# A change to a kernel

A Trainium2 kernel in Tile. Each change is traced through the code before it is run; then its result is given, and at the end why.

## The inputs

From the reference program:

~~~python
kernel_name = 'mk_perceiver_d1_seqx_r2_02f293'
~~~

The reference program's inputs, by name, type and shape:

~~~text
x: float32 [16, 64, 512]
ctx_768: float32 [16, 512, 384]
L0_xattn_Wq: float32 [512, 512]
L0_xattn_Wk: float32 [384, 512]
L0_xattn_Wv: float32 [384, 512]
L0_xattn_Wo: float32 [512, 512]
L0_xattn_bo: float32 [512]
L0_attn_Wq: float32 [512, 512]
L0_attn_Wk: float32 [512, 512]
L0_attn_Wv: float32 [512, 512]
L0_attn_Wf: float32 [16, 512]
L0_attn_Wg1: float32 [32, 512]
L0_attn_Wg2: float32 [512, 32]
L0_attn_ln_w: float32 [512]
L0_attn_Wo: float32 [512, 512]
L0_ffn_gate_w: float32 [512, 8]
L0_ffn_w1: float32 [8, 512, 2048]
L0_ffn_b1: float32 [8, 2048]
L0_ffn_w2: float32 [8, 2048, 512]
L0_ffn_b2: float32 [8, 512]
~~~

## The kernel

This version passes the check below. Parts that the changes do not touch are left out, as marked.

~~~python
import math
from contextlib import ExitStack
import concourse.bass as bass
import concourse.tile as tile
from concourse import mybir
from concourse.masks import make_identity, make_upper_triangular
from concourse._compat import with_exitstack
F32 = mybir.dt.float32
F32R = mybir.dt.float32r
I32 = mybir.dt.int32
U32 = mybir.dt.uint32
BF16 = mybir.dt.bfloat16
AF = mybir.ActivationFunctionType
ALU = mybir.AluOpType
AX = mybir.AxisListType
PSUM = bass.MemoryType.PSUM
DRAM = bass.MemoryType.DRAM
P = 128
NB, NQ, D = 16, 64, 512
NL, DC = 512, 384
NH, HD = 8, 64
T = NB * NQ
NT = T // P
KD = D // P
KC = DC // P
KL = NL // P
EPS = 1e-5
NE, NF = 8, 2048
CAPS = [336, 304, 288, 272, 264, 256, 256, 256]
NOVER = -(-(T - min(CAPS)) // P)
SE = T + P
RING = 17
RAW = 6
S4 = 23
S2 = 11
NPAD = 2
LEAD = 1
FAR = float(1 << 20)
def f32(ap):
    return ap.bitcast(F32)
@with_exitstack
def block(
    ctx: ExitStack,
    tc: tile.TileContext,
    x, ctxT, ctxN, wq, wk, wv, wo, bo,
    gq, gk, gv, wgf, wg2, lnw, go,
    gate, w1, w2, b12,
    out,
):
    nc = tc.nc
    const = ctx.enter_context(tc.tile_pool(name="const", bufs=1))
    dram = ctx.enter_context(tc.tile_pool(name="dram", bufs=1, space=DRAM))
    small = ctx.enter_context(tc.tile_pool(name="small", bufs=3))
    ident = const.tile([P, P], F32, tag="ident", name="ident")
    make_identity(nc, ident)
    mhalf = const.tile([P, 1], F32, tag="mhalf", name="mhalf")
    nc.gpsimd.memset(mhalf, -0.5)
    def lo_of(lo, src, hi, eng=None):
        (eng or nc.vector).tensor_tensor(lo, src, f32(hi), ALU.subtract)
    def mm3(ps, sh, sl, mh, ml, first, last):
        nc.tensor.matmul(ps, sh, mh, start=first, stop=False)
        nc.tensor.matmul(ps, sh, ml, start=False, stop=False)
        nc.tensor.matmul(ps, sl, mh, start=False, stop=last)
    def layernorm(dst, src, eps, key):
        st = small.tile([P, 6], F32, tag="ln_st", name=f"ln_st_{key}")
        nc.vector.bn_stats(st, src)
        mv = small.tile([P, 2], F32, tag="ln_mv", name=f"ln_mv_{key}")
        nc.vector.bn_aggr(mv, st)
        rs = small.tile([P, 1], F32, tag="ln_rs", name=f"ln_rs_{key}")
        nc.gpsimd.tensor_scalar(rs, mv[:, 1:2], eps, None, ALU.add)
        nc.gpsimd.tensor_tensor(rs, rs, mhalf, ALU.pow)
        nc.vector.tensor_scalar(dst, src, mv[:, 0:1], rs, ALU.subtract, ALU.mult)
    iotap = const.tile([P, 2], F32, tag="iotap", name="iotap")
    nc.gpsimd.iota(iotap, pattern=[[0, 2]], base=0, channel_multiplier=1, allow_small_or_imprecise_dtypes=True)
    iota8 = const.tile([P, NE], F32, tag="iota8", name="iota8")
    nc.gpsimd.iota(iota8, pattern=[[1, NE]], base=0, channel_multiplier=0, allow_small_or_imprecise_dtypes=True)
    estart = const.tile([P, NE], F32, tag="estart", name="estart")
    nc.gpsimd.tensor_scalar(estart, iota8, float(SE), None, ALU.mult)
    tri = const.tile([P, P], BF16, tag="tri", name="tri")
    make_upper_triangular(nc, tri, val=1.0, diag=False)
    ones = const.tile([P, P], BF16, tag="ones", name="ones")
    nc.gpsimd.memset(ones, 1.0)
    run = const.tile([P, NE], BF16, tag="run", name="run")
    nc.gpsimd.memset(run, 0.0)
    euler = const.tile([P, 1], F32, tag="euler", name="euler")
    nc.gpsimd.memset(euler, math.e)
    cap = const.tile([P, 64], F32, tag="cap", name="cap")
# ... lines 88 to 92 left out
    reset = const.tile([16, 2, 64], F32, tag="reset", name="reset")
    nc.gpsimd.memset(reset, 1.0)
    nc.gpsimd.memset(reset[:, :, 0:1], 0.0)
    lw = const.tile([P, KD], F32, tag="lw", name="lw")
    nc.sync.dma_start(lw, lnw)
    a_d = [dram.tile([4, P, KC, 512], F32, tag=f"a_d{g}", name=f"a_d{g}") for g in range(4)]
    xs_d = [dram.tile([P, 2, D], F32, tag=f"xs_d{t}", name=f"xs_d{t}") for t in range(NT)]
    x1_d = [dram.tile([P, D], F32, tag=f"x1_d{t}", name=f"x1_d{t}") for t in range(NT)]
    dc_d = [dram.tile([P, 16, 64], F32, tag=f"dc_d{t}", name=f"dc_d{t}") for t in range(NT)]
    g_d = [dram.tile([96, P], F32, tag=f"g_d{t}", name=f"g_d{t}") for t in range(NT)]
    f_d = [dram.tile([2, 16, 64], F32, tag=f"f_d{t}", name=f"f_d{t}") for t in range(NT)]
    xn_d = dram.tile([T, D], F32, tag="xn_d", name="xn_d")
    tab_d = dram.tile([NE * SE, 4], F32, tag="tab_d", name="tab_d")
    main = ctx.enter_context(ExitStack())
    ring = main.enter_context(tc.tile_pool(name="ring", bufs=RING))
    rawp = main.enter_context(tc.tile_pool(name="rawp", bufs=RAW))
    pool4 = main.enter_context(tc.tile_pool(name="pool4", bufs=S4))
    pool2 = main.enter_context(tc.tile_pool(name="pool2", bufs=S2))
    psum = main.enter_context(tc.tile_pool(name="psum", bufs=2, space=PSUM))
    def s4(shape, dt, name):
        return pool4.tile(shape, dt, tag="s4", name=name)
    def s2(shape, dt, name):
        return pool2.tile(shape, dt, tag="s2", name=name)
    def pst(shape, name):
        return psum.tile(shape, F32, tag="t", name=name, bufs=2)
    def psu(shape, name):
        return psum.tile(shape, F32, tag="u", name=name, bufs=2)
    def psw(shape, name):
        return psum.tile(shape, F32, tag="w", name=name, bufs=4)
    turn = [0]
    def split(hi, lo, raw, pool_share=0):
        nc.scalar.copy(hi, raw)
        turn[0] += 1
        on_pool = pool_share and turn[0] % pool_share == 0
        lo_of(lo, raw, hi, nc.gpsimd if on_pool else nc.vector)
    def stream(src, key, n=512, pool_share=0, scale=None):
        c = ring.tile([P, 2, 512], F32R, tag="ring", name=f"c_{key}")
        r = rawp.tile([P, 512], F32, tag="raw", name=f"r_{key}")
        nc.sync.dma_start(r[:, 0:n], src)
        if scale is not None:
            nc.vector.tensor_scalar(r[:, 0:n], r[:, 0:n], scale, None, ALU.mult)
        split(c[:, 0, 0:n], c[:, 1, 0:n], r[:, 0:n], pool_share)
        return c
    gw = const.tile([P, KD, NE], F32, tag="gw", name="gw")
    GT = 256
    NG = T // GT
    def normed(g):
        xs = [s4([P, KD, GT], F32R, f"pxs_{g}_{i}") for i in range(2)]
        for u in range(GT // P):
            t = g * (GT // P) + u
            xt = s2([P, D], F32, f"pxt_{t}")
            nc.sync.dma_start(xt, x[t * P:(t + 1) * P, :])
            layernorm(xt, xt, EPS, f"a{t}")
            pt = pst([P, KD, P], f"ppt_{t}")
            for k in range(KD):
                nc.tensor.transpose(pt[:, k, :], xt[:, k * P:(k + 1) * P], ident)
            cs = slice(u * P, (u + 1) * P)
            nc.scalar.copy(xs[0][:, :, cs], pt)
            lo_of(xs[1][:, :, cs], pt, xs[0][:, :, cs])
        return xs
    def queries(g, xs):
        qd = [s4([P, 4, GT], F32R, f"qd_{g}_{i}") for i in range(2)]
        ql = [s4([64, 4, GT], F32R, f"ql_{g}_{i}") for i in range(2)]
        for j in range(4):
            pq = psu([P, GT], f"pq_{g}_{j}")
            js = slice(j * P, (j + 1) * P)
            for k in range(KD):
                mm3(pq, wqc[k][:, 0, js], wqc[k][:, 1, js], xs[0][:, k, :], xs[1][:, k, :], k == 0, k == KD - 1)
            for u in range(2):
                i, h = j // 2, 2 * (j % 2) + u
                src = pq[64 * u:64 * u + 64, :]
                nc.scalar.mul(qd[i][0:64, h, :], src, 0.125)
                nc.scalar.mul(qd[i][64:128, h, :], src, 0.125)
                nc.vector.scalar_tensor_tensor(
                    ql[i][:, h, :], src, 0.125, f32(qd[i][0:64, h, :]), ALU.mult, ALU.subtract)
        return qd, ql
    def fold(g, qd, ql, chunks=range(KC)):
        nb = GT // NQ
        for c in chunks:
            st = [s4([P, 2, NH, NQ], F32, f"ast_{g}_{c}_{i}") for i in range(2)]
            cs = slice(c * P, (c + 1) * P)
            for h in range(0, NH, 2):
                pa = psw([P, 2, nb, NQ], f"pa_{g}_{c}_{h}")
                for u in range(2):
                    pf = pa[:, u].rearrange("p b q -> p (b q)")
                    i, hh = (h + u) // 4, (h + u) % 4
                    nc.tensor.matmul(pf, stk[h + u][:, cs], qd[i][:, hh, :], start=True, stop=False)
                    nc.tensor.matmul(pf, stk[h + u][0:64, cs], ql[i][:, hh, :], start=False, stop=True)
                for i in range(2):
                    dst = st[i][:, :, h:h + 2, :].rearrange("p b h q -> p h b q")
                    src = pa[:, :, 2 * i:2 * i + 2, :]
                    if i or h == 0:
                        nc.vector.tensor_copy(dst, src)
                    else:
                        nc.scalar.copy(dst, src)
            for i in range(2):
                nc.sync.dma_start(
                    a_d[g][2 * i:2 * i + 2, :, c, :].rearrange("b p f -> p b f"),
                    st[i].rearrange("p b h q -> p b (h q)"))
    xs = [normed(0)]
    wqc = [stream(wq[:, k, :], f"wq{k}") for k in range(KD)]
    stk = []
    for h in range(NH):
        r = rawp.tile([P, 512], F32, tag="raw", name=f"rawk_{h}")
        nc.sync.dma_start(r[:, 0:DC], wk[:, h, :])
        if h % 2 == 0:
            pair = s4([P, 2, DC], F32R, f"stk_{h}")
        w = pair[:, h % 2, :]
        nc.scalar.copy(w, r[:, 0:DC])
        lo_of(w[64:128, :], r[64:128, 0:DC], w[64:128, :])
        stk.append(w)
    qq = []
    for g in range(NG):
        if g + 1 < NG:
            xs.append(normed(g + 1))
        qq.append(queries(g, xs[g]))
        if g > 0:
            fold(g - 1, *qq[g - 1])
    def load(b):
        aa, tt = [], []
        for c in range(KC):
            aa.append(stream(a_d[b // 4][b % 4, :, c, :], f"a{b}_{c}"))
            tt.append(stream(ctxT[b, :, c, :], f"t{b}_{c}"))
        nn = [stream(ctxN[b, :, l, :], f"n{b}_{l}", DC, 1) for l in range(KL)]
        return aa, tt, nn
    def resident(src, n, tag):
        ws = []
        for i in range(n):
            w = s4([P, 2, 512], F32R, f"{tag}_{i}")
            r = rawp.tile([P, 512], F32, tag="raw", name=f"raw_{tag}_{i}")
            nc.sync.dma_start(r, src[:, i, :])
            split(w[:, 0, :], w[:, 1, :], r)
            ws.append(w)
        return ws
    def scores(b, hp, aa, tt):
        pss = psu([P, NL], f"s_{b}_{hp}")
        hs = slice(hp * P, (hp + 1) * P)
        for c in range(KC):
            mm3(pss, aa[c][:, 0, hs], aa[c][:, 1, hs], tt[c][:, 0, :], tt[c][:, 1, :], c == 0, c == KC - 1)
        nm = small.tile([P, 1], F32, tag="nm", name=f"nm_{b}_{hp}")
        nc.vector.tensor_reduce(nm, pss, AX.X, ALU.max, negate=True)
        p = s2([P, NL], F32, f"p_{b}_{hp}")
        sm = small.tile([P, 1], F32, tag="sm", name=f"sm_{b}_{hp}")
        nc.scalar.activation(p, pss, AF.Exp, bias=nm, accum_out=sm)
        ri = small.tile([P, 1], F32, tag="ri", name=f"ri_{b}_{hp}")
        nc.vector.reciprocal(ri, sm)
        nc.vector.tensor_scalar(p, p, ri, None, ALU.mult)
        return p
    def transp(b, hp, p, pt):
        pp = pst([P, KL, P], f"t_{b}_{hp}")
        for l in range(KL):
            nc.tensor.transpose(pp[:, l, :], p[:, l * P:(l + 1) * P], ident)
        hs = slice(hp * P, (hp + 1) * P)
        for i in range(2):
            ls = slice(2 * i, 2 * i + 2)
            nc.scalar.copy(pt[i][0][:, :, hs], pp[:, ls, :])
            lo_of(pt[i][1][:, :, hs], pp[:, ls, :], pt[i][0][:, :, hs])
    def ctx_av(b, c, nn, pt, o):
        po = psw([P, NH, NQ], f"o_{b}_{c}")
        pf = po.rearrange("p h q -> p (h q)")
        cs = slice(c * P, (c + 1) * P)
        for l in range(KL):
            mm3(pf, nn[l][:, 0, cs], nn[l][:, 1, cs], pt[l // 2][0][:, l % 2, :], pt[l // 2][1][:, l % 2, :], l == 0, l == KL - 1)
        nc.scalar.copy(o[0][:, :, b % 2, :], po)
        lo_of(o[1][:, :, b % 2, :], po, o[0][:, :, b % 2, :])
    def value_fold(t, oo):
        at = s4([P, 2, KD, P], F32R, f"at_{t}")
# ... lines 260 to 288 left out
    def spread(t, xn):
        pt = pst([P, KD, P], f"tx1_{t}")
        for k in range(KD):
            nc.tensor.transpose(pt[:, k, :], xn[:, k * P:(k + 1) * P], ident)
        xs = s4([P, 2, KD, P], F32R, f"xs_{t}")
        nc.scalar.copy(xs[:, 0], pt)
        lo_of(xs[:, 1], pt, xs[:, 0])
        nc.sync.dma_start(xs_d[t], f32(xs).rearrange("p i k q -> p i (k q)"))
        return xs
    def decays(t, xs):
# ... lines 299 to 301 left out
        g1 = small.tile([96, P], F32R, tag="g1", name=f"g1_{t}", bufs=2)
# ... lines 303 to 306 left out
        az = small.tile([16, P], F32, tag="az", name=f"az_{t}", bufs=2)
        nc.scalar.activation(az, pf[32:48, :], AF.Abs)
        nc.scalar.activation(az, az, AF.Exp, scale=-1.0)
        nc.scalar.activation(az, az, AF.Ln, bias=1.0)
        nc.vector.scalar_tensor_tensor(az, pf[32:48, :], 0.0, az, ALU.min, ALU.subtract)
        fc = small.tile([16, P], F32, tag="fc", name=f"fc_{t}", bufs=2)
# ... lines 313 to 319 left out
    def decay_matrix(t, fc, fb):
        pft = psw([P, 16], f"pft_{t}")
        nc.tensor.transpose(pft, fc, ident[0:16, 0:16])
        fs = small.tile([P, 16], F32, tag="fs", name=f"fs_{t}")
        nc.vector.tensor_copy(fs, pft)
        nc.vector.tensor_tensor(fb, fb, fs.unsqueeze(2).to_broadcast([P, 16, 64]), ALU.subtract)
        nc.gpsimd.tensor_tensor(fb, fb, cap.unsqueeze(1).to_broadcast([P, 16, 64]), ALU.add)
        nc.scalar.activation(fb, fb, AF.Exp)
        nc.sync.dma_start(dc_d[t], fb)
    nxt = load(0)
    wgs = const.tile([P, 2, KD, 48], F32R, tag="wgs", name="wgs")
    rg = rawp.tile([P, KD, 48], F32, tag="raw", name="raw_wg")
# ... lines 332 to 334 left out
    todo = []
    def later(when, fn):
        todo.append((when, fn))
    def due(when):
        for item in [i for i in todo if i[0] <= when]:
            todo.remove(item)
            item[1]()
    def finish(t, b, oo):
        box = {}
        def put(key, fn):
            def go():
                box[key] = fn()
            return go
        later((b, 1), put("at", lambda: value_fold(t, oo)))
        later((b, 2), put("xn", lambda: project(t, box["at"])))
        later((b, 3), put("xs", lambda: spread(t, box["xn"])))
        later((b + 1, 0), put("f", lambda: decays(t, box["xs"])))
        later((b + 1, 2), put("d", lambda: decay_matrix(t, *box["f"])))
    box = {}
    puts = []
    def sparse_tiles(i, *names):
        for nm in names:
            z = s4([P, 8, 2, 64], F32, f"{nm}{i}")
            nc.vector.memset(z, 0.0)
            pads[nm, i] = z
    def halves(t):
        return [(b, slice(64 * b, 64 * b + 64)) for b in range(2)]
    def front(t):
        def pad(n):
            return pads[n, t % NPAD]
        def fetch():
            xs = s4([P, 2, KD, P], F32R, f"gxs_{t}")
            nc.gpsimd.dma_start(xs.rearrange("p i k q -> p i (k q)"), xs_d[t])
            g1 = small.tile([96, P], F32R, tag="g1", name=f"gg1_{t}", bufs=2)
            nc.gpsimd.dma_start(g1, g_d[t])
            box["xs", t] = xs
            box["g1", t] = g1
        def dense(name):
            xs = box["xs", t]
            pm = psw([P, D], f"p{name}_{t}")
            for k in range(KD):
                w = glw[name][k]
                mm3(pm, xs[:, 0, k, :], xs[:, 1, k, :], w[:, 0, :], w[:, 1, :], k == 0, k == KD - 1)
            return pm
        def keys():
            pk = dense("gk")
            ks = s2([P, D], F32, f"ks_{t}")
            nc.scalar.activation(ks, pk, AF.Silu)
            k2 = s2([P, D], F32, f"k2_{t}")
            nc.vector.tensor_tensor(k2, ks, ks, ALU.mult)
            ss = small.tile([P, 16], F32, tag="ss", name=f"ss_{t}")
            nc.vector.tensor_reduce(ss, k2.rearrange("p (h e) -> p h e", h=16), AX.X, ALU.add)
            nc.vector.tensor_scalar(ss, ss, 1e-24, None, ALU.max)
            nc.gpsimd.tensor_tensor(ss, ss, mhalf.to_broadcast([P, 16]), ALU.pow)
            kp = pad("kp")
            kv = ks.rearrange("p (h e) -> p h e", h=16)
            for b, bs in halves(t):
                nc.vector.tensor_tensor(
                    kp[bs, :, b, :].rearrange("p j (h e) -> p j h e", h=2),
                    kv[bs].rearrange("p (j h) e -> p j h e", h=2),
                    ss[bs].rearrange("p (j h) -> p j h", h=2).unsqueeze(3).to_broadcast([64, 8, 2, 32]), ALU.mult)
        def silu_rows(name, n):
            dst = pad(n)
            pm = dense(name)
            for b, bs in halves(t):
                nc.scalar.activation(dst[bs, :, b, :], pm[bs].rearrange("p (j e) -> p j e", j=8), AF.Silu)
        def gates():
            pg = psw([P, D], f"pg_{t}")
            nc.tensor.matmul(pg, box["g1", t], box["w2s"], start=True, stop=True)
            th = s2([P, 8, 2, 32], F32, f"gth_{t}")
            nc.scalar.activation(th.rearrange("p j h e -> p (j h e)"), pg, AF.Tanh, scale=0.5)
            box["th", t] = th
        return [fetch, keys, lambda: silu_rows("gq", "qp"), lambda: silu_rows("gv", "vp"), gates]
    def middle(t):
        def pad(n):
            return pads[n, t % (2 if n == "qt" else NPAD)]
        def fetch():
            dc = s4([P, 16, 64], F32, f"dc_{t}")
            nc.sync.dma_start(dc, dc_d[t])
            box["dc", t] = dc
        def turn_q():
            qp, qt = pad("qp"), pad("qt")
            for s in range(2):
                pt = pst([P, 4, P], f"tq_{t}_{s}")
                for j in range(4):
                    nc.tensor.transpose(pt[:, j, :], qp[:, 4 * s + j].rearrange("p b e -> p (b e)"), ident)
                for b in range(2):
                    for h in range(2):
                        rs = slice(64 * b + 32 * h, 64 * b + 32 * h + 32)
                        dst = qt[rs, 4 * s:4 * s + 4, h, :]
                        src = pt[rs, :, 64 * b:64 * b + 64]
                        if h:
                            nc.scalar.copy(dst, src)
                        else:
                            nc.vector.tensor_copy(dst, src)
        def turn_k():
            kp = pad("kp")
            kt = s4([P, 8, P], F32, f"kt_{t}")
            for s in range(2):
                pt = pst([P, 4, P], f"tk_{t}_{s}")
                for j in range(4):
                    nc.tensor.transpose(pt[:, j, :], kp[:, 4 * s + j].rearrange("p b e -> p (b e)"), ident)
                if s:
                    nc.vector.tensor_copy(kt[:, 4 * s:4 * s + 4, :], pt)
                else:
                    nc.scalar.copy(kt[:, 4 * s:4 * s + 4, :], pt)
            box["kt", t] = kt
        def weigh(s):
            kt, dc, qt = box["kt", t], box["dc", t], pad("qt")
            pss = psu([P, 4, P], f"ps_{t}_{s}")
            for j in range(4):
                i = 4 * s + j
                nc.tensor.matmul(pss[:, j, :], kt[:, i, :], qt[:, i].rearrange("p h t -> p (h t)"), start=True, stop=True)
            pa = s2([P, 4, P], F32, f"pa_{t}_{s}")
            nc.vector.tensor_tensor(pa, pss, dc[:, 8 * s:8 * s + 8, :].rearrange("p (j h) t -> p j (h t)", h=2), ALU.mult)
            box["pa", t, s] = pa
        def values(s):
            th, pa, vp = box["th", t], box["pa", t, s], pad("vp")
            if s == 0:
                box["o2", t] = s2([P, 8, 2, 32], F32, f"o2_{t}")
            o2 = box["o2", t]
            po = psu([P, 4, 2, 64], f"po_{t}_{s}")
            for j in range(4):
                i = 4 * s + j
                nc.tensor.matmul(po[:, j].rearrange("p b e -> p (b e)"), pa[:, j, :],
                                 vp[:, i].rearrange("p b e -> p (b e)"), start=True, stop=True)
            for b, bs in halves(t):
                for h in range(2):
                    nc.vector.scalar_tensor_tensor(
                        o2[bs, 4 * s:4 * s + 4, h, :], th[bs, 4 * s:4 * s + 4, h, :], 1.0,
                        po[64 * h:64 * h + 64, :, b, 32 * h:32 * h + 32], ALU.add, ALU.mult)
            if s:
                o = o2.rearrange("p j h e -> p (j h e)")
                layernorm(o, o, 4 * EPS, f"c{t}")
        return [fetch, turn_q, turn_k, lambda: (weigh(0), weigh(1)), lambda: (values(0), values(1))]
    def back(t):
        def turn_o():
            o = box["o2", t].rearrange("p j h e -> p (j h e)")
            pt = pst([P, KD, P], f"to_{t}")
            for k in range(KD):
                nc.tensor.transpose(pt[:, k, :], o[:, k * P:(k + 1) * P], ident)
            ot = s4([P, 2, KD, P], F32R, f"ot_{t}")
            nc.scalar.copy(ot[:, 0], pt)
            lo_of(ot[:, 1], pt, ot[:, 0])
            box["ot", t] = ot
            x1 = s2([P, D], F32, f"x1_{t}")
            nc.sync.dma_start(x1, x1_d[t])
            box["x1", t] = x1
        def close():
            ot, x1 = box["ot", t], box["x1", t]
            pw = psw([P, D], f"pw2_{t}")
            for k in range(KD):
                w = glw["go"][k]
                mm3(pw, ot[:, 0, k, :], ot[:, 1, k, :], w[:, 0, :], w[:, 1, :], k == 0, k == KD - 1)
            nc.vector.tensor_tensor(x1, pw, x1, ALU.add)
            nc.sync.dma_start(out[t * P:(t + 1) * P, :], x1)
            xe = s2([P, D], F32, f"xe_{t}")
            layernorm(xe, x1, EPS, f"d{t}")
            nc.sync.dma_start(xn_d[t * P:(t + 1) * P, :], xe)
            box["xe", t] = xe
        return [turn_o, close]
    def route(t):
        def turn_x():
            xe = box["xe", t]
            pt = pst([P, KD, P], f"tx_{t}")
            for k in range(KD):
                nc.tensor.transpose(pt[:, k, :], xe[:, k * P:(k + 1) * P], ident)
            xt = s2([P, KD, P], F32, f"xt_{t}")
            nc.scalar.copy(xt, pt)
            box["xt", t] = xt
        def choose():
            xt = box["xt", t]
            pl = psw([P, NE], f"pl_{t}")
            for k in range(KD):
                nc.tensor.matmul(pl, xt[:, k, :], gw[:, k, :], start=k == 0, stop=k == KD - 1)
            lg = small.tile([P, NE], F32, tag="lg", name=f"lg_{t}")
            nc.vector.tensor_copy(lg, pl)
            v8 = small.tile([P, 8], F32, tag="v8", name=f"v8_{t}")
            nc.vector.max(v8, lg)
            i8 = small.tile([P, 8], U32, tag="i8", name=f"i8_{t}")
            nc.vector.max_index(i8, v8, lg)
            ix = small.tile([P, 2], F32, tag="ix", name=f"ix_{t}")
            nc.vector.tensor_copy(ix, i8[:, 0:2])
            mk = small.tile([P, 2, NE], F32, tag="mk", name=f"mk_{t}")
            for i in range(2):
                nc.vector.tensor_scalar(mk[:, i, :], iota8, ix[:, i:i + 1], None, ALU.is_equal)
            ms = small.tile([P, NE], BF16, tag="ms", name=f"ms_{t}")
            nc.vector.tensor_tensor(ms, mk[:, 0, :], mk[:, 1, :], ALU.add)
            box["mk", t] = v8, mk, ms
        def place():
            v8, mk, ms = box["mk", t]
            pp = psw([P, NE], f"pp_{t}")
            nc.tensor.matmul(pp, tri, ms, start=True, stop=False)
            nc.tensor.matmul(pp, ones, run, start=False, stop=True)
            pb = small.tile([P, NE], F32, tag="pb", name=f"pb_{t}")
            nc.vector.tensor_tensor(pb, pp, estart, ALU.add)
            sl = small.tile([P, 2, NE], F32, tag="sl", name=f"sl_{t}")
            nc.vector.tensor_tensor(sl, mk, pb.unsqueeze(1).to_broadcast([P, 2, NE]), ALU.mult)
            sf = small.tile([P, 2], F32, tag="sf", name=f"sf_{t}")
            nc.vector.tensor_reduce(sf, sl, AX.X, ALU.add)
            si = small.tile([P, 2], I32, tag="si", name=f"si_{t}")
            nc.vector.tensor_copy(si, sf)
            nc.vector.tensor_tensor(run, run, ms, ALU.add)
            dv = small.tile([P, 1], F32, tag="dv", name=f"dv_{t}")
            nc.vector.tensor_tensor(dv, v8[:, 1:2], v8[:, 0:1], ALU.subtract)
            nc.gpsimd.tensor_tensor(dv, euler, dv, ALU.pow)
            rw = small.tile([P, 2, 4], F32, tag="rw", name=f"rw_{t}")
            nc.vector.tensor_scalar(rw[:, :, 0:2], iotap.unsqueeze(2).to_broadcast([P, 2, 2]), float(t * P), None, ALU.add)
            nc.vector.memset(rw[:, :, 3:4], 0.0)
            dn = small.tile([P, 1], F32, tag="dn", name=f"dn_{t}")
            nc.vector.tensor_scalar(dn, dv, 1.0, None, ALU.add)
            nc.vector.reciprocal(rw[:, 0, 2:3], dn)
            nc.vector.tensor_tensor(rw[:, 1, 2:3], dv, rw[:, 0, 2:3], ALU.mult)
            for i in range(2):
                put = nc.gpsimd.indirect_dma_start(
                    tab_d, bass.IndirectOffsetOnAxis(si[:, i:i + 1], 0), rw[:, i, :], None,
                    bounds_check=NE * SE - 1, oob_is_err=False)
                for other in puts:
                    tc.declare_no_dep(put.ins, other.ins, reason="no two choices share a slot")
                puts.append(put)
        return [turn_x, choose, place]
    def load_gla(n, src, scaled=False):
        glw[n] = [stream(src[:, k, :], f"{n}{k}", scale=lw[:, k:k + 1] if scaled else None) for k in range(KD)]
    def load_small():
        nc.sync.dma_start(gw, gate)
        tz = s2([P, NE * SE // P, 4], F32, "tz")
        nc.gpsimd.memset(tz, 0.0)
        nc.gpsimd.memset(tz[:, :, 1:2], FAR)
        nc.sync.dma_start(tab_d.rearrange("(p r) c -> p r c", p=P), tz)
    def load_gate():
        w2r = s2([96, D], F32, "w2r")
        for i in range(3):
            nc.sync.dma_start(w2r[32 * i:32 * i + 32, :], wg2)
        w2s = s2([96, D], F32R, "w2s")
        nc.scalar.copy(w2s, w2r)
        lo_of(w2s[32:64, :], w2r[32:64, :], w2s[32:64, :])
        box["w2s"] = w2s
    glw = {}
    pads = {}
    F = {t: front(t) for t in range(NT)}
    M = {t: middle(t) for t in range(NT)}
    B = {t: back(t) for t in range(NT)}
    R = {t: route(t) for t in range(NT)}
    for c in range(KC):
        later((0, c + 1), lambda c=c: fold(NG - 1, *qq[NG - 1], chunks=[c]))
    later((16, 0), lambda: sparse_tiles(0, "kp", "qp", "vp"))
    later((16, 0), F[0][0])
    later((16, 1), lambda: load_gla("gq", gq))
    later((16, 2), F[0][1])
    later((16, 3), lambda: load_gla("gv", gv))
    later((16, 3), F[0][2])
    for b in range(NB + 1):
        cur = None
        if b < NB:
            aa, tt, nn = nxt
            if b + 1 < NB:
                nxt = load(b + 1)
            pt = [[s4([P, 2, 512], F32R, f"pt_{b}_{l}_{i}") for i in range(2)] for l in range(2)]
            p = [None] * 4
            cur = (b, nn, pt, p)
        if b == 2:
            wvs = resident(wv, KC, "wvs")
            wos = resident(wo, KD, "wos")
        for hp in range(4):
            if cur is not None:
                p[hp] = scores(b, hp, aa, tt)
            if hp == 0 and prev is not None:
                transp(prev[0], 3, prev[3][3], prev[2])
                if prev[0] % 2 == 0:
                    oo = [[s4([P, NH, 2, NQ], F32R, f"oo_{b}_{c}_{i}") for i in range(2)] for c in range(KC)]
            due((b, hp))
            if hp > 0 and prev is not None:
                ctx_av(prev[0], hp - 1, prev[1], prev[2], oo[hp - 1])
            if hp > 0 and cur is not None:
                transp(b, hp - 1, p[hp - 1], pt)
        if prev is not None and prev[0] % 2:
            finish(prev[0] // 2, b + 1, oo)
        if b == 3:
            load_small()
        if b == NB - 1:
            load_gla("gk", gk)
        prev = cur
    load_gate()
    load_gla("go", go, True)
    def do(stage, t, i):
        if 0 <= t < NT:
            stage[t][i]()
    def steps(*items):
        for item in items:
            if item is not None:
                stage, t, i = item
                if 0 <= t < NT:
                    stage[t][i]()
    last = NB + 1
    for s in range(NT):
        f, m, k, r = s, s - LEAD, s - LEAD - 1, s - LEAD - 2
        if s == 0:
            sparse_tiles(0, "qt")
        if s == 1:
            sparse_tiles(1, "qt")
        if 0 < s < NPAD:
            sparse_tiles(s, "kp", "qp", "vp")
        if s > 0:
            steps((F, f, 0), (M, m, 0), (M, m, 1), (F, f, 1))
        due((last + s, 1))
        steps((R, r, 0), (M, m, 2), (B, k, 0))
        if s > 0:
            steps((F, f, 2))
# ... lines 643 to 646 left out
    ms = list(range(NT - LEAD, NT))
    bs = list(range(NT - LEAD - 1, NT))
    rs = list(range(NT - LEAD - 2, NT))
    for i in range(5):
        for t in ms:
            steps((M, t, i))
            if i == 2 and bs[0] < NT - LEAD:
                steps((B, bs[0], 0))
            if i == 3 and bs[0] < NT - LEAD:
                steps((B, bs.pop(0), 1))
    for t in bs:
        steps((B, t, 0))
        steps((R, rs[0], 0), (R, rs[0], 1))
        steps((B, t, 1))
        steps((R, rs.pop(0), 2))
    for t in rs:
        steps((R, t, 0), (R, t, 1), (R, t, 2))
    pc = psu([P, NE], "pc")
    nc.tensor.matmul(pc, ones, run, start=True, stop=True)
    key = const.tile([P, NE], F32, tag="key", name="key")
    nc.vector.scalar_tensor_tensor(key, pc, 8.0, iota8, ALU.mult, ALU.subtract)
    order = const.tile([P, 8], F32, tag="order", name="order")
    nc.vector.max(order, key)
    perm = const.tile([P, 8], U32, tag="perm", name="perm")
    nc.vector.max_index(perm, order, key)
    def rows(r, i):
        return min(P, CAPS[r] - i * P)
    def expert(r):
        return nc.sync.value_load(perm[0:1, r:r + 1], min_val=0, max_val=NE - 1)
    def gather(r, e):
        cap_r, nblk = CAPS[r], -(-CAPS[r] // P)
        tb = small.tile([P, 3, 4], F32, tag="tb", name=f"tb_{r}", bufs=3)
        ti = small.tile([P, 3, 2], I32, tag="ti", name=f"ti_{r}", bufs=3)
        nc.sync.dma_start(tb[:, 0:nblk, :], tab_d[bass.ds(e * SE, nblk * P), :].rearrange("(i p) c -> p i c", p=P))
        nc.vector.tensor_copy(ti[:, 0:nblk, :], tb[:, 0:nblk, 0:2])
        bs = small.tile([P, 1, 20], F32, tag="bs", name=f"bs_{r}", bufs=3)
        nc.sync.dma_start(bs, b12[:, bass.ds(e, 1), :])
        xs = [s4([P, 2, cap_r], F32R, f"exs_{r}_{k}") for k in range(KD)]
        for i in range(nblk):
            n = rows(r, i)
            xg = s2([P, D], F32, f"xg_{r}_{i}")
            nc.gpsimd.indirect_dma_start(
                xg[0:n], None, xn_d, bass.IndirectOffsetOnAxis(ti[0:n, i, 0:1], 0),
                bounds_check=T - 1, oob_is_err=False)
            pt = pst([P, KD, P], f"et_{r}_{i}")
            for k in range(KD):
                nc.tensor.transpose(pt[:, k, 0:n], xg[0:n, k * P:(k + 1) * P], ident[0:n, 0:n])
            cs = slice(i * P, i * P + n)
            for k in range(KD):
                nc.scalar.copy(xs[k][:, 0, cs], pt[:, k, 0:n])
                lo_of(xs[k][:, 1, cs], pt[:, k, 0:n], xs[k][:, 0, cs])
        return tb, ti, bs, xs
    def expert_stream(w, e, fg, name):
        return [stream(w[bass.ds(e, 1), fg, :, 512 * i:512 * i + 512].rearrange("e p f -> p (e f)"), f"{name}_{i}")
                for i in range(4)]
    def up(r, fg, w, bs, xs):
        gs = [s4([P, 2, CAPS[r]], F32R, f"gs_{r}_{fg}_{f}") for f in range(4)]
        for f in range(4):
            pu = psu([P, CAPS[r]], f"pu_{r}_{fg}_{f}")
            fs = slice(f * P, (f + 1) * P)
            for k in range(KD):
                mm3(pu, w[k][:, 0, fs], w[k][:, 1, fs], xs[k][:, 0, :], xs[k][:, 1, :], k == 0, k == KD - 1)
            g = s2([P, CAPS[r]], F32, f"g_{r}_{fg}_{f}")
            nc.scalar.activation(g, pu, AF.Gelu, bias=bs[:, 0, 4 * fg + f:4 * fg + f + 1])
            nc.scalar.copy(gs[f][:, 0, :], g)
            lo_of(gs[f][:, 1, :], g, gs[f][:, 0, :])
        return gs
    def down(r, fg, w, gs, py):
        for k in range(KD):
            for f in range(4):
                mm3(py[k], w[f][:, 0, k * P:(k + 1) * P], w[f][:, 1, k * P:(k + 1) * P], gs[f][:, 0, :], gs[f][:, 1, :],
                    fg == 0 and f == 0, fg == 3 and f == 3)
    def combine(r, tb, ti, bs, py):
        yt = [s4([P, 2, CAPS[r]], F32, f"yt_{r}_{k}") for k in range(2)]
        for k in range(KD):
            nc.vector.tensor_scalar(yt[k // 2][:, k % 2], py[k], bs[:, 0, 16 + k:17 + k], None, ALU.add)
        for i in range(-(-CAPS[r] // P)):
            n = rows(r, i)
            pt = pst([P, KD, P], f"ey_{r}_{i}")
            for k in range(KD):
                nc.tensor.transpose(pt[0:n, k, :], yt[k // 2][:, k % 2, i * P:i * P + n], ident)
            y = s2([P, D], F32, f"y_{r}_{i}")
            nc.vector.tensor_scalar(y[0:n], pt[0:n].rearrange("p k q -> p (k q)"), tb[0:n, i, 2:3], None, ALU.mult)
            nc.gpsimd.indirect_dma_start(
                out, bass.IndirectOffsetOnAxis(ti[0:n, i, 1:2], 0), y[0:n], None,
                bounds_check=T - 1, oob_is_err=False, compute_op=ALU.add)
    pend = None
    e = expert(0)
    wu = expert_stream(w1, e, 0, "w1_0_0")
    nxt = e, gather(0, e)
    for r in range(NE):
        e, (tb, ti, bs, xs) = nxt
        py = [psw([P, CAPS[r]], f"py_{r}_{k}") for k in range(KD)]
        for fg in range(4):
            if r + fg > 0:
                wu = expert_stream(w1, e, fg, f"w1_{r}_{fg}")
            gs = up(r, fg, wu, bs, xs)
            if pend is not None:
                down(*pend[0])
                if pend[1] is not None:
                    combine(*pend[1])
            wd = expert_stream(w2, e, fg, f"w2_{r}_{fg}")
            pend = ((r, fg, wd, gs, py), (r, tb, ti, bs, py) if fg == 3 else None)
            if fg == 0 and r + 1 < NE:
                f = expert(r + 1)
                nxt = f, gather(r + 1, f)
    down(*pend[0])
    combine(*pend[1])
    main.close()
    with ExitStack() as ph:
        sb = ph.enter_context(tc.tile_pool(name="pe_sb", bufs=1))
        ps = ph.enter_context(tc.tile_pool(name="pe_ps", bufs=1, space=PSUM))
        caps = sb.tile([P, NE], F32, tag="caps", name="caps")
        for r in range(NE):
            nc.gpsimd.memset(caps[:, r:r + 1], float(8 * CAPS[r]))
        ov = sb.tile([P, NE], F32, tag="ov", name="ov")
        nc.vector.tensor_tensor(ov, order, caps, ALU.subtract)
        need = sb.tile([P, 3, NE], F32, tag="need", name="need")
        nc.vector.tensor_scalar(need[:, 0, :], ov, 0.0, None, ALU.is_gt)
        some = sb.tile([P, 1], F32, tag="some", name="some")
        nc.vector.tensor_reduce(some, need[:, 0, :], AX.X, ALU.add)
        somei = sb.tile([P, 1], I32, tag="somei", name="somei")
        nc.vector.tensor_copy(somei, some)
        over = nc.values_load(somei[0:1, 0:1], min_val=0, max_val=NE)
        with tc.If(over > 0):
            for j in range(1, NOVER):
                nc.vector.scalar_tensor_tensor(need[:, 0, :], ov, float(8 * P * j), need[:, 0, :], ALU.is_gt, ALU.add)
            nc.vector.tensor_copy(need[:, 1, :], perm)
            nc.vector.tensor_scalar(caps, caps, 0.125, None, ALU.mult)
            nc.vector.scalar_tensor_tensor(need[:, 2, :], need[:, 1, :], float(SE), caps, ALU.mult, ALU.add)
            plan = sb.tile([P, 3, NE], I32, tag="plan", name="plan")
            nc.vector.tensor_copy(plan, need)
            with tc.For_i(0, NE, 1) as r:
# ... lines 780 to 782 left out
                with tc.For_i(0, blocks, 1) as j:
                    tb = sb.tile([P, 4], F32, tag="tb", name="otb")
                    ti = sb.tile([P, 2], I32, tag="ti", name="oti")
                    nc.sync.dma_start(tb, tab_d[bass.ds(row + j * P, P), :])
                    nc.vector.tensor_copy(ti, tb[:, 0:2])
                    xg = sb.tile([P, D], F32, tag="xg", name="oxg")
                    nc.gpsimd.indirect_dma_start(
                        xg, None, xn_d, bass.IndirectOffsetOnAxis(ti[:, 0:1], 0), bounds_check=T - 1, oob_is_err=False)
                    pt = ps.tile([P, KD, P], F32, tag="t", name="oet")
                    for k in range(KD):
                        nc.tensor.transpose(pt[:, k, :], xg[:, k * P:(k + 1) * P], ident)
                    xt = sb.tile([P, KD, P], F32, tag="oxt", name="oxt")
                    nc.vector.tensor_copy(xt, pt)
                    bs = sb.tile([P, 1, 20], F32, tag="bs", name="obs")
                    nc.sync.dma_start(bs, b12[:, bass.ds(e, 1), :])
                    py = [ps.tile([P, P], F32, tag=f"y{k}", name=f"opy_{k}") for k in range(KD)]
                    for fg in range(4):
                        r1 = sb.tile([P, 1, 2048], F32, tag="r1", name=f"or1_{fg}")
                        nc.sync.dma_start(r1, w1[bass.ds(e, 1), fg].rearrange("e p f -> p e f"))
                        r2 = sb.tile([P, 1, 2048], F32, tag="r2", name=f"or2_{fg}")
                        nc.sync.dma_start(r2, w2[bass.ds(e, 1), fg].rearrange("e p f -> p e f"))
                        g = sb.tile([P, 4, P], F32, tag="g", name=f"og_{fg}")
                        for f in range(4):
                            pu = ps.tile([P, P], F32, tag="u", name=f"opu_{fg}_{f}")
# ... lines 807 to 814 left out
                    yt = sb.tile([P, KD, P], F32, tag="yt", name="oyt")
                    for k in range(KD):
                        nc.vector.tensor_scalar(yt[:, k, :], py[k], bs[:, 0, 16 + k:17 + k], None, ALU.add)
                    pt2 = ps.tile([P, KD, P], F32, tag="t", name="oey")
                    for k in range(KD):
                        nc.tensor.transpose(pt2[:, k, :], yt[:, k, :], ident)
                    y = sb.tile([P, D], F32, tag="y", name="oy")
# ... lines 822 to 825 left out
def layout(inputs):
    import numpy as np
    def pm(w):
        w = np.asarray(w)
        k = w.shape[0] // P
        return w.reshape(k, P, -1).transpose(1, 0, 2)
# ... lines 832 to 856 left out
def kernel(**inputs):
# ... lines 858 to 862 left out
    for name, a in layout(inputs).items():
        a = _np.ascontiguousarray(a)
        arrays[f"in_{name}"] = a
        args.append(nc.dram_tensor(f"in_{name}", a.shape, mybir.dt.from_np(a.dtype), kind="ExternalInput").ap())
    out = nc.dram_tensor("out_0", (T, D), F32, kind="ExternalOutput").ap()
# ... lines 868 to 872 left out
~~~

## The check

Each version is built for the chip and then run in the instruction-level simulator with its race detector on. The run must end, and the outputs must be finite and agree with the reference within bounds. A version can fail by a data race, a semaphore race, a deadlock, NaN or inf, wrong values, a read of memory that it has not written, or a refusal by the build. The simulator fills memory that was never written with NaN and refuses most reads of bytes that still belong to an earlier tile. Tile gives a tile its slot at its first write; tiles of one tag take their slots in the order in which the code first writes them, while other ready work may be reordered; a deadlock over slots is found when the kernel is built.

## Change 1, to the kernel above

~~~diff
--- before.py
+++ after.py
@@ -29,9 +29,10 @@
 CAPS = [336, 304, 288, 272, 264, 256, 256, 256]
 NOVER = -(-(T - min(CAPS)) // P)
 SE = T + P
-RING = 17
+RING = 12
 RAW = 6
 S4 = 23
+S3 = 8
 S2 = 11
 NPAD = 2
 LEAD = 1
@@ -106,11 +107,14 @@
     main = ctx.enter_context(ExitStack())
     ring = main.enter_context(tc.tile_pool(name="ring", bufs=RING))
     rawp = main.enter_context(tc.tile_pool(name="rawp", bufs=RAW))
+    pool3 = main.enter_context(tc.tile_pool(name="pool3", bufs=S3))
     pool4 = main.enter_context(tc.tile_pool(name="pool4", bufs=S4))
     pool2 = main.enter_context(tc.tile_pool(name="pool2", bufs=S2))
     psum = main.enter_context(tc.tile_pool(name="psum", bufs=2, space=PSUM))
     def s4(shape, dt, name):
         return pool4.tile(shape, dt, tag="s4", name=name)
+    def s3(shape, dt, name):
+        return pool3.tile(shape, dt, tag="s3", name=name)
     def s2(shape, dt, name):
         return pool2.tile(shape, dt, tag="s2", name=name)
     def pst(shape, name):
@@ -125,8 +129,11 @@
         turn[0] += 1
         on_pool = pool_share and turn[0] % pool_share == 0
         lo_of(lo, raw, hi, nc.gpsimd if on_pool else nc.vector)
-    def stream(src, key, n=512, pool_share=0, scale=None):
-        c = ring.tile([P, 2, 512], F32R, tag="ring", name=f"c_{key}")
+    def stream(src, key, n=512, pool_share=0, scale=None, room=None):
+        if room is None:
+            c = ring.tile([P, 2, n], F32R, tag="ring", name=f"c_{key}")
+        else:
+            c = room([P, 2, n], F32R, f"c_{key}")
         r = rawp.tile([P, 512], F32, tag="raw", name=f"r_{key}")
         nc.sync.dma_start(r[:, 0:n], src)
         if scale is not None:
@@ -213,7 +220,7 @@
         for c in range(KC):
             aa.append(stream(a_d[b // 4][b % 4, :, c, :], f"a{b}_{c}"))
             tt.append(stream(ctxT[b, :, c, :], f"t{b}_{c}"))
-        nn = [stream(ctxN[b, :, l, :], f"n{b}_{l}", DC, 1) for l in range(KL)]
+        nn = [stream(ctxN[b, :, l, :], f"n{b}_{l}", DC, 1, room=s3) for l in range(KL)]
         return aa, tt, nn
     def resident(src, n, tag):
         ws = []
@@ -696,11 +703,11 @@
                 nc.scalar.copy(xs[k][:, 0, cs], pt[:, k, 0:n])
                 lo_of(xs[k][:, 1, cs], pt[:, k, 0:n], xs[k][:, 0, cs])
         return tb, ti, bs, xs
-    def expert_stream(w, e, fg, name):
-        return [stream(w[bass.ds(e, 1), fg, :, 512 * i:512 * i + 512].rearrange("e p f -> p (e f)"), f"{name}_{i}")
+    def expert_stream(w, e, fg, name, room=None):
+        return [stream(w[bass.ds(e, 1), fg, :, 512 * i:512 * i + 512].rearrange("e p f -> p (e f)"), f"{name}_{i}", room=room)
                 for i in range(4)]
     def up(r, fg, w, bs, xs):
-        gs = [s4([P, 2, CAPS[r]], F32R, f"gs_{r}_{fg}_{f}") for f in range(4)]
+        gs = [s3([P, 2, CAPS[r]], F32R, f"gs_{r}_{fg}_{f}") for f in range(4)]
         for f in range(4):
             pu = psu([P, CAPS[r]], f"pu_{r}_{fg}_{f}")
             fs = slice(f * P, (f + 1) * P)
@@ -745,7 +752,7 @@
                 down(*pend[0])
                 if pend[1] is not None:
                     combine(*pend[1])
-            wd = expert_stream(w2, e, fg, f"w2_{r}_{fg}")
+            wd = expert_stream(w2, e, fg, f"w2_{r}_{fg}", s4)
             pend = ((r, fg, wd, gs, py), (r, tb, ti, bs, py) if fg == 3 else None)
             if fg == 0 and r + 1 < NE:
                 f = expert(r + 1)
~~~

### Trace

**Step 1. Hunks in order.**
1. `RING` goes 17 to 12, and `S3 = 8` is new.
2. A pool `pool3` (tag "s3", 8 buffers) and the helper `s3` are added.
3. `stream` takes `room`. Without it the tile stays in tag "ring", now shaped `[P, 2, n]`; with it the tile comes from that helper.
4. `load` sends the four `nn` tiles of a batch to s3.
5. `expert_stream` passes `room` on.
6. `up` takes `gs` from s3 instead of s4.
7. The `w2` streams `wd` go to s4 instead of ring.

No semaphore, index or PSUM tag is edited.

**Step 2. Shapes and operands.** `nn` has n = DC = 384, so its tile is `[P, 2, 384]`. `split` writes `c[:, 0, 0:n]` and `c[:, 1, 0:n]`, which is all of it. `ctx_av` reads `nn[l][:, 0, cs]` with `cs` up to 384, inside the tile. `gs` is `[P, 2, CAPS[r]]`, at most 336 wide, and is written by the copy and `lo_of` in `up` before `down` reads it. `wd` is `[P, 2, 512]`, with the same two writers as before. Every operand remains F32R in SBUF, so no engine rule changes. No unwritten read arises.

**Step 3. Space.** Before: ring 17 × 4096 = 69632, rawp 6 × 2048 = 12288, s4 23 × 4096 = 94208, s2 11 × 2048 = 22528, together 198656. After: ring 12 × 4096 = 49152 and s3 8 × 3072 = 24576, so the four old pools plus s3 come to 202752, growth 4096.

The printed const tiles, rounded to 32 bytes, are 512 + 4·32 (mhalf, iotap, iota8, estart) + 256 + 256 + 32 + 32 + 256 + 512 + 32 + 128 + 1536 + 96 = 3776. The printed small tags come to about 6048: 3072 for g1, az and fc, the rest statistics times three. The sum is 212576 bytes. The Trainium skill's SBUF page gives about 208 KiB usable, 212992 bytes. The printed tiles fit by a few hundred bytes. Any small tile in the omitted lines of `decays`, `project` or `value_fold` could tip this, so a refusal stays possible but is not shown.

**Step 4. s3 in the attention loop.** Can `load(b+1)` stall for ever? At b = 0, nn0 and nn1 fill 8 slots. At b = 1, `load(2)` needs slots of nn0, whose last reads are `ctx_av(0, 0..2)` in trips hp = 1..3 of iteration 1, traced later. Those need `pt` of batch 0, whose `p` tiles come from scores(0), and `nn0`. They need nothing of load(2). At b = 15 no load follows. The raw slots held by waiting nn tiles delay only later raw users: `wvs` and `wos` in iteration 2 come after load(3), and their first reader is `finish(0)` in iteration 3, after `ctx_av(1, ...)` has freed nn1. No cycle here.

**Step 5. Ring in the attention loop.** Each load now takes aa 3 + tt 3 = 6 ring slots. Two loads make 12, exactly the count. `load(b+1)` reuses the six of b−1, whose scores all ended in iteration b−1. The four `wqc` tiles before it end with `queries(3)`. This phase closes.

**Step 6. Ring during the GLA phase.** Who else calls `stream` without `room`? `load_gla` does: `glw[n] = [stream(src[:, k, :], ...) for k in range(KD)]`, four tiles for each of "gk", "gq", "gv" and "go". Order of first writes: gk at `b == NB - 1`, gq at (16, 1), gv at (16, 3), go after the loop. That is 16 ring tiles.

How long do they live? `dense("gk")`, `dense("gq")` and `dense("gv")` are called by `front(t)` for every t from 0 to 7, so the last gk read is `keys` of t = 7, traced at s = 7 by `steps((F, f, 0), ..., (F, f, 1))`. `glw["go"]` is read by `close` for each t. With 17 slots all 16 fit with one spare. With 12, gk, gq and gv fill the ring once batch 15's tiles are released, and the first go tile must take a slot that some gk, gq or gv tile releases.

**Step 7. Can gk be released before go is needed?** Release of gk waits for `keys` at t = 7; gq and gv wait for `silu_rows` at t = 7. Each of those begins with `pm = psw([P, D], ...)` in tag "w" (4 buffers). Where does `close(0)` come? Part of the body at lines 643 to 646 is omitted, but the printed line `steps((R, r, 0), (M, m, 2), (B, k, 0))` runs `turn_x(0)` at s = 3, which reads `box["xe", 0]`, set only at the end of `close(0)`. So `close(0)` is traced before that point, well before any part of F[7].

`close(0)` first writes `pw2_0` in tag "w" by `mm3(pw, ot..., w[:, 0, :], ...)` with `w = glw["go"][k]`. Tiles of a tag are first written in code order, so pgk_7, pgq_7 and pgv_7 cannot be written before pw2_0.

The chain:
- pw2_0 needs go's values.
- go's first write needs a ring slot.
- Every ring slot is held by gk, gq or gv until F[7].
- F[7]'s `dense` tiles in "w" stand behind pw2_0.

**Step 8. Could reordering break the circle?** Other ready work may move, but not first writes within one tag, so no schedule puts F[7] ahead of pw2_0. Nor can an expert `w1` stream help, since it stands behind go in the ring. The circle is certain on every schedule.

**Step 9. Remaining places.** In the expert phase, `gs` has 4 tiles per fg and is read one step later by `down`, so 8 slots hold two groups. s4 holds up to 8 `exs`, 8 `wd` and 2 `yt`, 18 of 23. The ring there carries only `w1`. None of these adds a fault.

**Step 10. Weighing.** The space total is close but fits on the printed tiles. The ring shortage for go is certain: 16 long-lived tiles in 12 slots, with the release behind the waiter. The forecast is that the build finds a slot deadlock at the loading of "go".

Verdict before the run: it deadlocks (chance of passing: 3 in 100).

### Result

The version deadlocked.

~~~text
DeadlockException: Deadlock detected!
Tile rw_3_6779 (needed by I-6780, InstTensorScalarPtr from kernel.py::549) is waiting for a slot of tag 'rw' of pool 'small' (bufs=3); all of that tag's slots are held by rw_0_6110, rw_1_6333, rw_2_6556.
Tile c_go0_5450 (needed by I-5454, InstTensorCopy from kernel.py::128) is waiting for a slot of tag 'ring' of pool 'ring' (bufs=12); all of that tag's slots are held by c_gk0_5243, c_gk1_5248, c_gk2_5253, c_gk3_5258, c_gq0_5312, c_gq1_5317, c_gq2_5322, c_gq3_5327, c_gv0_5393, c_gv1_5398, c_gv2_5403, c_gv3_5408.
Tile gg1_4_6156 (needed by I-6157, InstDMACopy from kernel.py::376) is waiting for a slot of tag 'g1' of pool 'small' (bufs=2); all of that tag's slots are held by gg1_2_5763, gg1_3_5933.
If the tiles on a line above must be live at the same time, raise bufs= for their tag or give some of them another tag.
  line 875, in kernel: with tile.TileContext(nc) as tc:
~~~

## Trying a fix

Steps 6 and 7 found this fault: `c_go0` waits for one of the 12 ring slots, all held by the gk, gq and gv tiles. The waits of `rw_3` behind `rw_0` to `rw_2`, and of `gg1_4` behind `gg1_2` and `gg1_3`, follow from it.

~~~diff
--- before.py
+++ after.py
@@ -561,6 +561,6 @@
                 puts.append(put)
         return [turn_x, choose, place]
-    def load_gla(n, src, scaled=False):
-        glw[n] = [stream(src[:, k, :], f"{n}{k}", scale=lw[:, k:k + 1] if scaled else None) for k in range(KD)]
+    def load_gla(n, src, scaled=False, room=None):
+        glw[n] = [stream(src[:, k, :], f"{n}{k}", scale=lw[:, k:k + 1] if scaled else None, room=room) for k in range(KD)]
     def load_small():
         nc.sync.dma_start(gw, gate)
@@ -623,5 +623,4 @@
         prev = cur
     load_gate()
-    load_gla("go", go, True)
     def do(stage, t, i):
         if 0 <= t < NT:
@@ -639,4 +638,5 @@
             sparse_tiles(0, "qt")
         if s == 1:
+            load_gla("go", go, True, s4)
             sparse_tiles(1, "qt")
         if 0 < s < NPAD:
~~~

The ring then holds exactly 12 long-lived weights. The four go tiles enter s4 at s = 1, before `close(0)` and after `value_fold(7)` has released `oo` and `wvs`. With 8 pads, 4 go tiles and the passing tiles, s4 stays within its 23, the left-out lines likely adding one. No pool grows, but a left-out early read of go would fail. A pass is likely. Chance of passing: 84 in 100.

The patched version passed the check.

The run confirms that go in s4, with gk, gq and gv left on the ring, ends the slot wait; the patched version was not run on a chip. The patch cures the fault and keeps `RING = 12`. It gives up go's place ahead of the `s` loop, and no run tested whether that delay was needed. The count in s4 rests partly on left-out lines, as the forecast says.

## Why change 1 failed

The deciding rule is the check's: tiles of one tag are first written in code order. Tag "w" therefore keeps `pgk_7` behind `pw2_0`, while `pw2_0` waits for go and go waits for the readers of F[7].

Before the change `RING = 17` held all 16 GLA weight tiles with one slot to spare, so go never had to wait for those readers.

On a chip. The build stops while the instructions are being ordered, so no program exists and nothing reaches a chip.

The trace in hindsight. The forecast of the trace was right, and by the right cause: steps 6 and 7 decide the case and hold. Step 7 met left-out lines but rested on the printed `steps((R, r, 0), (M, m, 2), (B, k, 0))`, where r = 0 at s = 3.

Recounted for step 3: 202752 + 3776 + 6048 = 212576 bytes, a few hundred under about 208 KiB. Its const and small totals cover printed tiles only. The patched version passed, so the build accepts the space and no slot deadlock remains in the expert phase; the run does not give the exact margin or the counts of step 9.

To carry over. When a shared ring is shrunk, list every caller that stays on it and count the tiles alive together in each phase. Then ask whether the last readers of all the holders can run only after the waiting tile's first reader, through the data they need or through the order of first writes in some tag.
